# A change to a kernel

A Trainium2 kernel in raw Bass. Each change is traced through the code before it is run; then its result is given, and at the end why.

## The inputs

The reference program's inputs, by name, type and shape:

~~~text
x: float32 [4096, 128]
adj: float32 [4096, 4096]
L0_gnn_W1: float32 [128, 128]
L0_gnn_b1: float32 [128]
L0_gnn_W2: float32 [128, 128]
L0_gnn_b2: float32 [128]
L1_gnn_W1: float32 [128, 128]
L1_gnn_b1: float32 [128]
L1_gnn_W2: float32 [128, 128]
L1_gnn_b2: float32 [128]
L2_gnn_W: float32 [128, 128]
L3_gnn_weight: float32 [128, 128]
~~~

## The kernel

This version passes the check below. Parts that the changes do not touch are left out, as marked.

~~~python
# ... lines 1 to 3 stand in the diff
from contextlib import ExitStack
F32 = mybir.dt.float32
F32R = mybir.dt.float32r
U32 = mybir.dt.uint32
ACT = mybir.ActivationFunctionType
AX = mybir.AxisListType
N, D, P = 4096, 128, 128
PANELS = 4
PW = N // PANELS
KT = PW // P
PIECES = 16
JT = N // P // PIECES
BANK = 512
CH = PW // BANK
# ... lines 18 to 29 stand in the diff
    x_dram = {SUMS: x, NEAR: x, KNN: x, GCN2: nc.dram_tensor("x_after_0", [PANELS, P, KT * D], F32).ap(),
              HYPER: nc.dram_tensor("x_after_1", [PANELS, P, KT * D], F32).ap(),
              NORMED: nc.dram_tensor("x_after_2", [PANELS, P, KT * D], F32).ap()}
    scaled_rows = nc.dram_tensor("scaled_rows", [N, D], F32).ap()
    ctx = ExitStack()
    with ctx:
        def sem(name):
            return ctx.enter_context(nc.semaphore(name))
        arena_bytes = 211968
        ctx.enter_context(nc.sbuf_tensor("arena", [P, arena_bytes // 4], F32))
# ... lines 40 to 43 left out
        def place(name, shape, dtype):
            size = 4
            for s in shape:
                size *= s
            offset = top[0]
            top[0] += (size + 31) // 32 * 32
            assert top[0] <= base + arena_bytes, name
            return at_byte(name, shape, dtype, offset), offset
        raw, raw_at = place("raw", [RAW, JT, PW], F32)
        low = at_byte("low", [RAW, JT, PW], F32R, raw_at)
        high, high_at = place("high", [HI, JT, PW], F32R)
# ... lines 55 to 61 left out
        gathered = at_byte("gathered", [KT, TOP, D], F32, d_at)
        g_sum = at_byte("g_sum", [PW], F32, d_at)
        g_whole = at_byte("g_whole", [PW], F32, d_at + 4 * PW)
        t0, t0_at = place("t0", [PW], F32)
        t1, _ = place("t1", [PW], F32)
        t2, _ = place("t2", [PW], F32)
        a_sum = at_byte("a_sum", [JT, PW], F32, t0_at)
        xr, _ = place("xr", [PW], F32)
        w_names = ("w01", "w02", "w11", "w12", "w2", "w3")
        w = {n: place(n + "_sb", [D], F32)[0] for n in w_names}
        b02_bc, _ = place("b02_bc", [D], F32)
        b_cols, _ = place("b_cols", [3], F32)
        ident, _ = place("ident", [P], F32)
        ones, _ = place("ones", [P], F32)
        neg_half, _ = place("neg_half", [P], F32)
        ones_r, _ = place("ones_r", [P], F32R)
        z_tile_h = [place(f"z_tile_h{i}", [P], F32R)[0] for i in range(2)]
        z_tile_l = [place(f"z_tile_l{i}", [P], F32R)[0] for i in range(2)]
        top_v, _ = place("top_v", [KT, 8], F32)
        top_i, _ = place("top_i", [KT, 8], U32)
        near_i, _ = place("near_i", [N // P, TOP], U32)
        near_s, _ = place("near_s", [N // P, TOP], F32)
        ids, _ = place("ids", [KT, TOP], U32)
        dist, _ = place("dist", [KT, TOP], F32)
        a_rows, _ = place("a_rows", [N // P], F32)
        d_col, _ = place("d_col", [N // P], F32)
        s_col, _ = place("s_col", [N // P], F32)
# ... lines 89 to 94 stand in the diff
        ps = ctx.enter_context(nc.psum_tensor("ps", [P, 8 * BANK], F32))
        E0, E1 = 4 * BANK, 6 * BANK
        e0, e1 = ps[:, E0:E0 + PW], ps[:, E1:E1 + PW]
        def acc(p, lo=0, n=PW):
            return ps[:, bass.ds(p % 2 * PW + lo, n)]
        def part(t, p, n=PW):
            return t[:, bass.ds(p * n, n)]
        def rows(t):
# ... lines 103 to 108 stand in the diff
        raw_free = sem("raw_free")
        hi_ready, lo_dve, lo_pool = sem("hi_ready"), sem("lo_dve"), sem("lo_pool")
        acc_free = sem("acc_free")
        consts_in, consts_up = sem("consts_in"), sem("consts_up")
        xr_in, xr_used = sem("xr_in"), sem("xr_used")
# ... lines 114 to 116 left out
        def flag(name):
            if name not in S:
                S[name] = sem(name)
            return S[name]
        x_ready = {s: sem(f"x_ready{s}") for s in STREAMED}
        gathers = [sem(f"gathers{k}") for k in range(KT)]
        g_used = sem("g_used")
        x_stored = {s: sem(f"x_stored{s}") for s in (KNN, GCN2, HYPER, NORMED)}
        rows_stored = sem("rows_stored")
        def wait_apart(eng, which, value):
            eng.wait_ge(which, value)
            eng.sem_inc(flag("waited"), 1)
        class Chain:
            def __init__(self, eng, name, per):
                self.eng, self.sem, self.per = eng, flag(name), per
            def begin(self, p):
                self.p, self.k = p, 0
            def link(self, *ins, apart=False):
                for i in ins:
                    self.k += 1
                    i.then_inc(self.sem, 1)
                if apart:
                    wait_apart(self.eng, self.sem, self.per * self.p + self.k)
                else:
# ... lines 141 to 146 stand in the diff
            return RAW + PANELS * PIECES + piece(s, p, q) + 1
        def slot_use(s, p, q):
            return 16 * (2 * (4 * s + p) + q // RAW + 1)
        def low_count(s, p, q):
            mine = q in POOL_Q[s]
            n = sum(PANELS * (len(POOL_Q[r]) if mine else PIECES - len(POOL_Q[r])) for r in range(SMOOTH, s))
            each = len(POOL_Q[s]) if mine else PIECES - len(POOL_Q[s])
            rank = sum((r in POOL_Q[s]) == mine for r in range(q + 1))
# ... lines 155 to 162 left out
        def _(sp):
# ... lines 164 to 172 left out
        def _(pool):
            pool.memset(ident[:, :], 0.0).then_inc(consts_up, 1)
            pool.memset(ones[:, :], 1.0).then_inc(consts_up, 1)
            pool.memset(neg_half[:, :], -0.5).then_inc(consts_up, 1)
            pool.wait_ge(consts_up, 3)
            pool.affine_select(out=ident[:, :], in_=ident[:, :], compare_op=ALU.not_equal, fill=1.0,
# ... lines 179 to 191 stand in the diff
                if s == NORMED and q == 1:
                    pool.wait_ge(xr_in, 16 * xr_count(NORMED, p))
                    pool.wait_ge(flag("normed_acc"), 1 + p)
                    pool.tensor_tensor(rows(t1[:, :]), rows(xr[:, :]), bc(part(s_col, p, KT)), ALU.mult)\
                        .then_inc(flag("normed_sx"), 1)
            def panel(s, p, done, dp):
                for q in range(PIECES):
# ... lines 199 to 212 left out
            with pool.Fori(0, PANELS) as p:
                for k in range(KT):
# ... lines 215 to 218 left out
                    for n in range(TOP):
# ... lines 220 to 222 left out
                        ).then_inc(gathers[k], 16)
# ... lines 224 to 234 left out
        def _(act):
# ... lines 236 to 253 left out
            def store_x(s, p):
                act.wait_ge(flag(f"y_up{s}"), p + 1)
                dst = out if s == NORMED else x_dram[{KNN: GCN2, GCN2: HYPER, HYPER: NORMED}[s]]
                act.dma_start(dst[bass.ds(p, 1)].rearrange("o p n -> (o p) n"), t2[:, :]).then_inc(x_stored[s], 16)
            def read_acc(p, func=ACT.Copy, **kw):
                act.activation(t0[:, :], acc(p), func, **kw).then_inc(acc_free, 1)
            def finish(s, p, q):
                if q == 0 and s in XR_USERS:
                    load_x(s, p)
                if s == SUMS:
                    if q == 1:
                        act.wait_ge(flag("sums_shifted"), p + 1)
                        act.activation(c[:, 0:2, :], c[:, 0:2, :], ACT.Sqrt).then_inc(flag("sums_roots"), 1)
                    if q == 3:
                        act.wait_ge(flag("sums_dx"), p + 1)
                        act.activation(tiles(xh[0], p), rows(t2[:, :]), ACT.Copy).then_inc(flag("sums_xh"), 1)
                    if q == 4:
                        act.wait_ge(flag("sums_d_bc"), p + 1)
                        act.activation(part(d_bc, p, PW), ps[:, E0:E0 + PW], ACT.Copy).then_inc(flag("d_bc_up"), 1)
                if s == SMOOTH:
                    if q == 5:
                        act.wait_ge(flag("smooth_w"), p + 1)
                        act.activation(t1[:, :], e0, ACT.Identity, bias=b_cols[:, 0:1]).then_inc(flag("smooth_b"), 1)
                    if q == 7:
                        act.wait_ge(flag("smooth_z"), p + 1)
                        act.activation(part(zh, p, PW), t1[:, :], ACT.Copy).then_inc(flag("z_high"), 1)
                        act.activation(t2[:, :], t1[:, :], ACT.Square).then_inc(flag("z_square"), 1)
                    if q == 10:
                        act.wait_ge(flag("z_norms"), p + 1)
                        act.activation(part(h_rows, p, PW), e1, ACT.Copy).then_inc(flag("h_high"), 1)
                        act.activation(part(sq_col, p, KT), ps[:, E0:E0 + KT], ACT.Copy).then_inc(flag("sq_col_up"), 1)
                if s == NEAR:
# ... lines 286 to 292 left out
                    if q == 4:
                        act.wait_ge(flag("near_sums"), p + 1)
                        act.activation(c[:, 0, :], c[:, 0, :], ACT.Sqrt).then_inc(flag("near_roots"), 1)
                    if q == 7:
                        act.wait_ge(flag("near_dx"), p + 1)
                        act.activation(tiles(xh[0], p), rows(t0[:, :]), ACT.Copy).then_inc(flag("near_xh"), 1)
# ... lines 299 to 310 stand in the diff
                    if q == 1:
                        act.wait_ge(raw_free, consumed(s, p, PIECES - 1))
                        read_acc(p)
                    if q == 5:
                        act.wait_ge(flag("gcn1_w"), p + 1)
                        act.activation(t1[:, :], e0, ACT.Relu, bias=b_cols[:, 1:2]).then_inc(flag("gcn1_h"), 1)
                    if q == 9:
                        act.wait_ge(flag("gcn1_rows"), p + 1)
                        act.activation(tiles(xh[BUF[GCN2]], p), rows(e1), ACT.Copy).then_inc(flag("gcn1_xh"), 1)
                if s == GCN2:
                    if q == 1:
                        act.wait_ge(raw_free, consumed(s, p, PIECES - 1))
                        read_acc(p, ACT.Relu, bias=b_cols[:, 2:3])
                    if q == 5:
                        root(s, p)
                    if q == 6:
# ... lines 327 to 376 stand in the diff
                    if q == 4:
                        act.wait_ge(flag("normed_acc"), 1 + p + 1)
                        read_acc(p)
                    if q == 8:
# ... lines 381 to 383 left out
            def root(s, p):
                act.wait_ge(flag(f"var_up{s}"), p + 1)
                act.activation(c[:, 14, :], c[:, 14, :], ACT.Sqrt).then_inc(flag(f"root_up{s}"), 1)
            def rounded_x(s, p):
                src = {KNN: t2, GCN2: t1, HYPER: t0}[s]
                act.wait_ge(flag(f"new_x{s}"), p + 1)
                act.activation(tiles(xh[BUF[s + 1]], p), rows(src[:, :]), ACT.Copy).then_inc(flag(f"new_xh{s}"), 1)
# ... lines 391 to 402 left out
            def scores_out(p, q):
# ... lines 404 to 406 left out
                for r in range(2):
                    pair = q % 2 * 2 + r
                    act.wait_ge(flag("scores_up"), 4 * (KT * p + k) + pair + 1)
                    act.activation(scores[k % 2][:, pair * PW:(pair + 1) * PW], ps[:, pair * PW:(pair + 1) * PW],
                                   ACT.Copy).then_inc(flag("scores_out"), 1)
# ... lines 412 to 417 left out
            act.wait_ge(flag("searched"), 2 + N // P)
# ... lines 419 to 429 left out
        def _(dve):
            TT, TS, STT = dve.tensor_tensor, dve.tensor_scalar, dve.scalar_tensor_tensor
            sums = Chain(dve, "sums_dve", PIECES)
            near = Chain(dve, "near_dve", 3)
# ... lines 434 to 449 stand in the diff
                    dve.wait_ge(flag("sums_read"), 1 + p)
                    sums.begin(p)
                    ins = dve.tensor_copy(a_sum[:, :, :], raw[:, 0])
                else:
                    ins = TT(a_sum[:, :, :], a_sum[:, :, :], raw[:, q % RAW], ALU.add)
                ins.then_inc(raw_free, 1)
                dve.wait_ge(raw_free, RAW + PIECES * p + q + 1)
# ... lines 457 to 464 stand in the diff
                for j in range(JT):
                    n = JT * q + j
                    if n == 0:
# ... lines 468 to 478 stand in the diff
                ch = ln[s]
                ch.link(*[dve.bn_stats(stats[:, k, :], rows(src[:, :])[:, k, :]) for k in range(KT)], apart=True)
                ch.link(*[dve.bn_aggr(mv[:, k, :], stats[:, k, :]) for k in range(KT)])
                TS(c[:, 14, :], mv[:, :, 1], LN_EPS, None, ALU.add).then_inc(flag(f"var_up{s}"), 1)
            def normalise(s, p, src):
# ... lines 484 to 490 left out
                for k in range(KT):
                    last = TS(rows(t2[:, :])[:, k, :], rows(src[:, :])[:, k, :], mv[:, k, 0:1], c[:, 15, k:k + 1],
                              ALU.subtract, ALU.mult)
                    if k < KT - 1:
                        last.then_inc(flag(f"y_part{s}"), 1)
                dve.wait_ge(flag(f"y_part{s}"), (KT - 1) * (p + 1))
                last.then_inc(flag(f"y_up{s}"), 1)
# ... lines 498 to 502 left out
            def ratio(chain, src, lo, hi):
                chain.link(TS(c[:, lo, :], c[:, src, :], CLIP, None, ALU.min))
                chain.link(TS(c[:, hi, :], c[:, lo, :], 1.0, None, ALU.add),
                           TS(c[:, lo + 1, :], c[:, lo, :], -1.0, 1.0, ALU.mult, ALU.add))
                chain.link(dve.reciprocal(c[:, lo + 1, :], c[:, lo + 1, :]))
                return TT(c[:, hi, :], c[:, hi, :], c[:, lo + 1, :], ALU.mult)
            def finish(s, p, q):
                if s == SUMS:
                    if q == 0:
                        dve.wait_ge(flag("sums_read"), 1 + p + 1)
                        dve.tensor_copy(part(a_rows, p, KT), ps[:, E1:E1 + KT]).then_inc(flag("a_rows_up"), 1)
                        dve.tensor_copy(c[:, 0, :], ps[:, E1:E1 + KT]).then_inc(flag("a_rows_up"), 1)
                        TS(c[:, 1, :], ps[:, E1:E1 + KT], L3_EPS, None, ALU.add).then_inc(flag("sums_shifted"), 1)
                    if q == 2:
                        dve.wait_ge(flag("sums_roots"), p + 1)
                        dve.reciprocal(part(s_col, p, KT), c[:, 1, :]).then_inc(flag("s_col_up"), 1)
                        dve.reciprocal(part(d_col, p, KT), c[:, 0, :]).then_inc(flag("d_col_up"), 1)
# ... lines 520 to 529 left out
                if s == SMOOTH:
                    if q == 1:
                        dve.wait_ge(raw_free, consumed(s, p, PIECES - 1))
                        dve.wait_ge(flag("d_bc_up"), PANELS)
                        TT(t0[:, :], acc(p), part(d_bc, p, PW), ALU.mult).then_inc(acc_free, 1)
                    if q == 6:
                        dve.wait_ge(flag("smooth_b"), p + 1)
                        STT(t1[:, :], t1[:, :], 0.1, t1[:, :], ALU.mult, ALU.max).then_inc(flag("smooth_z"), 1)
# ... lines 538 to 541 left out
                    if q == 11:
                        dve.wait_ge(flag("h_high"), p + 1)
                        h = part(h_rows, p, PW)
                        TT(t2[:, :], e1, h.bitcast(F32), ALU.subtract).then_inc(flag("h_low"), 1)
                        dve.wait_ge(flag("h_low"), 2 * p + 1)
                        TS(t2[:, :], t2[:, :], ident[:, 1:2], None, ALU.mult).then_inc(flag("h_low"), 1)
                        dve.wait_ge(flag("h_low"), 2 * p + 2)
                        STT(h, h.bitcast(F32), ident[:, 0:1], t2[:, :], ALU.mult, ALU.add).then_inc(flag("h_up"), 1)
                if s == NEAR:
                    if q == 0:
# ... lines 552 to 555 left out
                        TS(dist[:, :, :], dist[:, :, :], 0.0, TINY, ALU.max, ALU.add).then_inc(flag("near_d2"), 1)
                        near.link(dve.tensor_copy(tiles(near_i, p), top_i[:, :, 0:TOP]))
                    if q == 3:
# ... lines 559 to 561 left out
                        TT(c[:, 0, :], c[:, 1, :], part(a_rows, p, KT), ALU.add).then_inc(flag("near_sums"), 1)
                    if q == 6:
                        dve.wait_ge(flag("near_roots"), p + 1)
                        dve.reciprocal(part(d2_col, p, KT), c[:, 0, :]).then_inc(flag("d2_col_up"), 1)
# ... lines 566 to 570 left out
                    if q == 8:
                        dve.wait_ge(flag("near_xh"), p + 1)
                        TT(tiles(xl[0], p), rows(t0[:, :]), tiles(xh[0], p).bitcast(F32), ALU.subtract)\
                            .then_inc(x_ready[KNN], 1)
                        dve.wait_ge(x_ready[KNN], p + 1)
                        dve.sem_inc(xr_used, 1)
# ... lines 577 to 598 stand in the diff
                        ch.begin(p)
                        ch.link(TT(rows(t1[:, :]), rows(e0), bc(part(d2_col, p, KT)), ALU.mult))
# ... lines 601 to 611 stand in the diff
                        dve.wait_ge(flag("gcn1_xh"), p + 1)
                        TT(tiles(xl[BUF[GCN2]], p), rows(e1), tiles(xh[BUF[GCN2]], p).bitcast(F32), ALU.subtract)\
                            .then_inc(x_ready[GCN2], 1)
                if s == GCN2:
                    if q == 4:
                        dve.wait_ge(flag("gcn2_rows"), p + 1)
                        dve.wait_ge(xr_in, 16 * xr_count(s, p))
                        ln[s].begin(p)
                        TT(t1[:, :], e0, xr[:, :], ALU.add).then_inc(xr_used, 1)
                        dve.wait_ge(xr_used, 1 + xr_count(s, p))
# ... lines 622 to 644 stand in the diff
                        mob.link(TT(c[:, 10, :], c[:, 10, :], c[:, 5, :], ALU.mult))
                        mob.link(TS(c[:, 10, :], c[:, 10, :], -1.0, 1.0, ALU.mult, ALU.add))
# ... lines 647 to 661 stand in the diff
                        hyp.link(TT(c[:, 2, :], c[:, 2, :], c[:, 3, :], ALU.subtract))
                        hyp.link(TT(c[:, 2, :], c[:, 2, :], c[:, 4, :], ALU.mult))
                        hyp.link(TT(c[:, 2, :], c[:, 2, :], c[:, 3, :], ALU.add))
                        hyp.link(dve.reciprocal(c[:, 2, :], c[:, 2, :]))
# ... lines 666 to 702 stand in the diff
                        hyp.end()
                        dve.wait_ge(xr_in, 16 * xr_count(s, p))
                        TT(t1[:, :], t1[:, :], xr[:, :], ALU.add).then_inc(xr_used, 1)
# ... lines 706 to 717 stand in the diff
                        dve.wait_ge(flag("normed_rows"), p + 1)
                        ch = ln[s]
                        ch.begin(p)
                        ch.link(TT(rows(t1[:, :]), rows(e0), bc(part(s_col, p, KT)), ALU.mult))
                        ch.link(TT(t1[:, :], t1[:, :], xr[:, :], ALU.add))
                        dve.sem_inc(xr_used, 1)
# ... lines 724 to 739 stand in the diff
                    finish(done, dp, q)
            for q in range(PIECES):
                add_piece(0, q)
            with dve.Fori(1, PANELS) as p:
                for q in range(PIECES):
# ... lines 745 to 766 left out
            dve.wait_ge(flag("searched"), 2 + N // P)
# ... lines 768 to 774 left out
            for q in range(PIECES):
                finish(NORMED, 3, q)
        @block.tensor
# ... lines 778 to 784 stand in the diff
                for i in range(CH):
                    last = mm(chunk(e0, i), weights[:, :], chunk(src, i), start=True, stop=True)
                last.then_inc(flag(name), 1)
            def by_tiles(name, dst, src, right):
                for k in range(KT):
                    last = mm(dst[:, k * D:(k + 1) * D], src[:, k * P:(k + 1) * P], right[:, :], start=True, stop=True)
                last.then_inc(flag(name), 1)
            def turned(name, dst, src):
                for k in range(KT):
                    last = pe.transpose(dst[:, k * D:(k + 1) * D], src[:, k * P:(k + 1) * P], ident[:, :])
                last.then_inc(flag(name), 1)
            def sums_down(name, col, *srcs):
                for k in range(KT):
                    for i, src in enumerate(srcs):
                        last = mm(ps[:, col + k:col + k + 1], src[:, k * P:(k + 1) * P], ones[:, 0:1],
                                  start=i == 0, stop=i == len(srcs) - 1)
                last.then_inc(flag(name), 1)
            def add_turned(name, p, src):
                for k in range(KT):
# ... lines 804 to 809 stand in the diff
                    pe.wait_ge(acc_free, evictions(s, p) - 2)
                if q % 4 == 0 and isinstance(p, int):
                    pe.wait_ge(x_ready[s], q // 4 + 1)
                pe.wait_ge(hi_ready, piece(s, p, q) + 1)
                for j in range(JT):
                    for x_part in (xh[b], xl[b]):
# ... lines 816 to 823 stand in the diff
                                  start=False, stop=(q, j) == (PIECES - 1, JT - 1) and not stays)
                last.then_inc(raw_free, 1)
            def finish(s, p, q):
                if s == SUMS:
                    if q == 4:
                        pe.wait_ge(flag("sums_diag"), p + 1)
                        for i in range(CH):
                            last = mm(chunk(e0, i), ones[:, :], chunk(xr, i), start=True, stop=True)
                        last.then_inc(flag("sums_d_bc"), 1)
                        pe.wait_ge(flag("sums_d_bc"), p + 1)
                        pe.sem_inc(xr_used, 1)
                if s == SMOOTH:
                    if q == 3:
                        pe.wait_ge(acc_free, evictions(s, p))
                        by_weights("smooth_w", t0, w["w01"])
                    if q == 9:
                        pe.wait_ge(flag("z_square"), p + 1)
                        for i in range(CH):
# ... lines 842 to 851 stand in the diff
                    if q == 3:
                        pe.wait_ge(acc_free, evictions(s, p))
                        by_weights("gcn1_w", t0, w["w11"])
                    if q == 7:
# ... lines 856 to 877 stand in the diff
                        add_turned("normed_acc", p, t1)
                    if q == 6:
                        pe.wait_ge(acc_free, evictions(s, p))
                        by_tiles("normed_rows", e0, t0, w["w3"])
            def panel(s, p, done, dp):
                for q in range(PIECES):
                    finish(done, dp, q)
                    product(s, p, q)
            def read_sums(p):
                pe.wait_ge(raw_free, RAW + PIECES * (p + 1))
# ... lines 888 to 900 left out
            with pe.Fori(0, PANELS) as p:
                for k in range(KT):
                    pe.wait_ge(flag("staged"), 2 * (KT * p + k + 1))
                    for i in range(8):
                        if i % CH == 0:
                            pe.wait_ge(flag("scores_out"), 4 * (KT * p + k) + i // CH + 1)
# ... lines 907 to 909 left out
                        last = mm(dst, z_tile_l[k % 2][:, :], chunk(zh, i), start=False, stop=False)
                        if i == 7:
                            last.then_inc(flag("staging_free"), 1)
                        last = mm(dst, ones_r[:, :], chunk(h_rows, i), start=False, stop=True)
                        if i % CH == CH - 1:
                            last.then_inc(flag("scores_up"), 1)
            pe.wait_ge(flag("scores_out"), 4 + 4 * N // P)
# ... lines 917 to 944 left out
~~~

## The check

Each version is built for the chip and then run in the instruction-level simulator with its race detector on. The run must end, and the outputs must be finite and agree with the reference within bounds. A version can fail by a data race, a semaphore race, a deadlock, NaN or inf, wrong values, a read of memory that it has not written, or a refusal by the build. The simulator fills memory that was never written with NaN and refuses most reads of bytes that still belong to an earlier tile.

## Change 1, to the kernel above

~~~diff
--- before.py
+++ after.py
@@ -1,3 +1,5 @@
+import math
+import numpy as np
 import concourse.bass as bass
 from concourse import mybir
 from concourse.alu_op_type import AluOpType as ALU
@@ -18,12 +20,15 @@
 RAW = 8
 HI = 4
 LN_EPS, L3_EPS, TOP = 1e-5, 1e-6, 4
-CLIP, MIN_NORM, TINY = 1.0 - 1e-5, 1e-15, 1e-10
+CLIP, MIN_NORM, TINY = float(np.float32(1.0 - 1e-5)), 1e-15, 1e-10
+ARTANH_CLIP = 0.5 * math.log((1.0 + CLIP) / (1.0 - CLIP))
 SUMS, SMOOTH, KNN, GCN1, GCN2, HYPER, NORMED = range(7)
 BUF = {SMOOTH: 0, KNN: 0, GCN1: 1, GCN2: 0, HYPER: 1, NORMED: 0}
 ZBUF = 1
 POOL_Q = {SMOOTH: (3, 7, 11, 15), KNN: (), GCN1: (3, 7, 11, 15), GCN2: (3, 7, 11, 15),
           HYPER: (0, 2, 4, 6, 8, 10, 12, 14), NORMED: (3, 7, 11, 15)}
+G_PE = (4, 6, 7, 9, 11, 13, 14)
+G_DVE = tuple(q for q in range(PIECES) if q not in G_PE)
 STREAMED = range(SMOOTH, NORMED + 1)
 NEAR = -1
 def build(nc, at, x, w01, b01, w02, b02, w11, b11, w12, b12, w2, w3, out):
@@ -89,6 +94,8 @@
         d2_col, _ = place("d2_col", [N // P], F32)
         sq_col, _ = place("sq_col", [N // P], F32)
         g_col, _ = place("g_col", [N // P], F32)
+        g_parts, _ = place("g_parts", [2 * N // P + P], F32R)
+        pick, _ = place("pick", [1], F32)
         stats, _ = place("stats", [KT, 6], F32)
         mv, _ = place("mv", [KT, 2], F32)
         c, _ = place("c", [16, KT], F32)
@@ -103,6 +110,8 @@
             return t.rearrange("p (t d) -> p t d", d=D)
         def tiles(t, p):
             return t[:, bass.ds(p * KT, KT), :]
+        def g_place(p):
+            return g_parts[:, bass.ds(p * (-2 * KT) + (PANELS - 1) * 2 * KT, 2 * KT)].rearrange("p (k i) -> p k i", i=2)
         def bc(t, n=D):
             return t.unsqueeze(2).to_broadcast([P, KT, n])
         loaded = [sem(f"loaded{i}") for i in range(RAW)]
@@ -141,6 +150,8 @@
                     self.eng.wait_ge(self.sem, self.per * self.p + self.k)
             def end(self):
                 assert self.k == self.per, (self.k, self.per)
+        def weighed(p, q):
+            return JT * (len(G_DVE) * p + sum(r <= q for r in G_DVE))
         def piece(s, p, q):
             return 16 * (4 * (s - SMOOTH) + p) + q
         def consumed(s, p, q):
@@ -179,13 +190,14 @@
                                base=0, pattern=[[-1, P]], channel_multiplier=1).then_inc(consts_up, 1)
             pool.tensor_copy(ones_r[:, :], ones[:, :]).then_inc(consts_up, 1)
             pool.sem_inc(flag("staging_free"), 2)
+            pool.memset(g_parts[:, 2 * N // P:].bitcast(F32), 0.0).then_inc(flag("g_padded"), 1)
             pool.sem_inc(g_used, KT)
             pool.wait_ge(consts_in, 16 * 10)
             def low_part(s, p, q):
                 slot = q % RAW
                 pool.wait_ge(hi_ready, piece(s, p, q) + 1)
-                if s == HYPER:
-                    pool.wait_ge(flag("g_sum_steps"), JT * PIECES * p + JT * (q + 1))
+                if s == HYPER and q in G_DVE:
+                    pool.wait_ge(flag("g_sum_steps"), weighed(p, q))
                 pool.tensor_tensor(low[:, slot], raw[:, slot], high[:, q % HI].bitcast(F32), ALU.subtract)\
                     .then_inc(lo_pool, 1)
             def finish(s, p, q):
@@ -299,12 +311,12 @@
                         act.dma_start(scaled_rows[bass.ds(p * PW, PW), :].rearrange("(t p) d -> p t d", p=P),
                                       rows(t0[:, :])).then_inc(rows_stored, 16)
                 if s == KNN:
-                    if q == 9:
+                    if q == 5:
                         act.wait_ge(flag("knn_acc"), p + 1)
                         read_acc(p)
-                    if q == 12:
+                    if q == 9:
                         root(s, p)
-                    if q == 13:
+                    if q == 10:
                         rounded_x(s, p)
                         store_x(s, p)
                 if s == GCN1:
@@ -327,50 +339,55 @@
                         act.wait_ge(flag(f"y_up{s}"), p + 1)
                         store_x(s, p)
                         act.activation(t1[:, :], t2[:, :], ACT.Square).then_inc(flag("gcn2_x_sq"), 1)
+                    if q == 7:
+                        act.wait_ge(flag("gcn2_x_norm"), p + 1)
+                        act.activation(c[:, 2, :], c[:, 0, :], ACT.Sqrt).then_inc(flag("gcn2_x_root"), 1)
                     if q == 8:
                         act.wait_ge(flag("gcn2_xt"), p + 1)
-                        act.activation(t0[:, :], e1, ACT.Copy).then_inc(flag("gcn2_xt_read"), 1)
+                        act.activation(t0[:, :], e0, ACT.Copy).then_inc(flag("gcn2_xt_read"), 1)
+                        act.wait_ge(flag("gcn2_ratio"), p + 1)
+                        act.activation(c[:, 5, :], c[:, 5, :], ACT.Ln).then_inc(flag("gcn2_ln"), 1)
                     if q == 10:
                         act.wait_ge(flag("gcn2_mx"), p + 1)
-                        act.wait_ge(flag("gcn2_x_norm"), p + 1)
                         act.activation(t1[:, :], e0, ACT.Square).then_inc(flag("gcn2_mx_sq"), 1)
+                    if q == 11:
                         act.wait_ge(flag("gcn2_mx_norm"), p + 1)
-                        act.activation(c[:, 2:4, :], c[:, 0:2, :], ACT.Sqrt).then_inc(flag("gcn2_roots"), 1)
-                    if q == 11:
-                        act.wait_ge(flag("gcn2_ratio"), p + 1)
-                        act.activation(c[:, 5, :], c[:, 5, :], ACT.Ln).then_inc(flag("gcn2_ln"), 1)
+                        act.activation(c[:, 3, :], c[:, 1, :], ACT.Sqrt).then_inc(flag("gcn2_mx_root"), 1)
+                    if q == 12:
                         act.wait_ge(flag("gcn2_arg"), p + 1)
                         act.activation(c[:, 5, :], c[:, 5, :], ACT.Tanh).then_inc(flag("gcn2_tanh"), 1)
+                    if q == 13:
+                        g_high = g_place(p)[:, :, 0]
+                        act.wait_ge(flag("gcn2_g"), p + 1)
+                        act.activation(g_high, part(g_col, p, KT), ACT.Copy)\
+                           .then_inc(flag("gcn2_g_high"), 1)
                         rounded_x(s, p)
                 if s == HYPER:
                     if q == 1:
                         act.wait_ge(raw_free, consumed(s, p, PIECES - 1))
                         read_acc(p)
-                    if q == 3:
-                        act.wait_ge(flag("hyper_rows"), p + 1)
+                        act.activation(t1[:, :], e1, ACT.Copy).then_inc(flag("den_rows_up"), 1)
+                    if q == 4:
+                        act.wait_ge(flag("hyper_den"), 1 + p + 1)
                         act.activation(t1[:, :], e0, ACT.Square).then_inc(flag("hyper_sq"), 1)
-                    if q == 4:
+                    if q == 5:
                         act.wait_ge(flag("hyper_norm"), p + 1)
                         act.activation(c[:, 0, :], c[:, 0, :], ACT.Sqrt).then_inc(flag("hyper_root"), 1)
-                    if q in (5, 7, 9):
-                        n = (q - 5) // 2
-                        act.wait_ge(flag("hyper_ratio"), 3 * p + n + 1)
+                    if q == 6:
+                        act.wait_ge(flag("hyper_ratio"), p + 1)
                         act.activation(c[:, 5, :], c[:, 5, :], ACT.Ln).then_inc(flag("hyper_ln"), 1)
-                    if q in (6, 8):
-                        n = (q - 6) // 2
-                        act.wait_ge(flag("hyper_arg"), 2 * p + n + 1)
-                        act.activation(c[:, 5, :], c[:, 5, :], ACT.Tanh).then_inc(flag("hyper_tanh"), 1)
-                    if q == 10:
+                    if q == 7:
                         act.wait_ge(flag("hyper_u"), p + 1)
                         act.activation(t0[:, :], t1[:, :], ACT.Square).then_inc(flag("hyper_u_sq"), 1)
+                    if q == 8:
                         act.wait_ge(flag("hyper_u_norm"), p + 1)
                         act.activation(c[:, 0, :], c[:, 0, :], ACT.Sqrt).then_inc(flag("hyper_u_root"), 1)
-                    if q == 11:
+                    if q == 9:
                         act.wait_ge(flag("hyper_un"), p + 1)
                         act.activation(c[:, 1, :], c[:, 0, :], ACT.Tanh).then_inc(flag("hyper_u_tanh"), 1)
-                    if q == 12:
+                    if q == 10:
                         root(s, p)
-                    if q == 13:
+                    if q == 11:
                         store_x(s, p)
                         rounded_x(s, p)
                 if s == NORMED:
@@ -434,16 +451,17 @@
             picks = Chain(dve, "picks_dve", TOP * KT)
             ln = {s: Chain(dve, f"norm_dve{s}", n) for s, n in
                   ((KNN, 2 + 2 * KT + 1), (GCN2, 2 * KT + 1), (HYPER, 2 * KT + 1), (NORMED, 2 + 2 * KT + 1))}
-            mob = Chain(dve, "mobius_dve", 16)
-            hyp = Chain(dve, "hyper_dve", 40)
+            mob = Chain(dve, "mobius_dve", 17)
+            hyp = Chain(dve, "hyper_dve", 23)
             dve.sem_inc(flag("searched"), 2)
             dve.sem_inc(acc_free, 2)
-            for which in (xr_used, *(flag(n) for n in ("normed_acc", "g_whole_up", "hyper_den", "sums_read"))):
+            for which in (xr_used, *(flag(n) for n in ("normed_acc", "g_whole_up", "hyper_den", "den_rows_up", "sums_read"))):
                 dve.sem_inc(which, 1)
             for which in (rows_stored, *x_stored.values()):
                 dve.sem_inc(which, 16)
             dve.wait_ge(consts_in, 16 * 10)
             dve.wait_ge(consts_up, 5)
+            TT(pick[:, :], ident[:, 0:1], ident[:, 1:2], ALU.add).then_inc(consts_up, 1)
             def add_piece(p, q):
                 dve.wait_ge(loaded[q % RAW], slot_use(SUMS, p, q))
                 if q == 0:
@@ -457,8 +475,8 @@
             def low_part(s, p, q):
                 slot = q % RAW
                 dve.wait_ge(hi_ready, piece(s, p, q) + 1)
-                if s == HYPER:
-                    dve.wait_ge(flag("g_sum_steps"), JT * PIECES * p + JT * (q + 1))
+                if s == HYPER and q in G_DVE:
+                    dve.wait_ge(flag("g_sum_steps"), weighed(p, q))
                 TT(low[:, slot], raw[:, slot], high[:, q % HI].bitcast(F32), ALU.subtract).then_inc(lo_dve, 1)
             def weigh_piece(p, q):
                 dve.wait_ge(hi_ready, piece(HYPER, p, q) + 1)
@@ -468,11 +486,11 @@
                         dve.wait_ge(flag("g_whole_up"), 1 + p)
                         ins = TS(g_sum[:, :], raw[:, 0, 0], g_col[:, 0:1], None, ALU.mult)
                     else:
-                        dve.wait_ge(flag("g_sum_steps"), JT * PIECES * p + n)
+                        dve.wait_ge(flag("g_sum_steps"), weighed(p, q) - JT + j)
                         ins = STT(g_sum[:, :], raw[:, q % RAW, j], g_col[:, n:n + 1], g_sum[:, :], ALU.mult, ALU.add)
                     ins.then_inc(flag("g_sum_steps"), 1)
-                if q == PIECES - 1:
-                    dve.wait_ge(flag("g_sum_steps"), JT * PIECES * (p + 1))
+                if q == G_DVE[-1]:
+                    dve.wait_ge(flag("g_sum_steps"), weighed(p, q))
                     dve.wait_ge(flag("hyper_den"), 1 + p)
                     dve.tensor_copy(g_whole[:, :], g_sum[:, :]).then_inc(flag("g_whole_up"), 1)
             def variances(s, p, src):
@@ -577,22 +595,22 @@
                 if s == KNN:
                     if q == 0:
                         picks.begin(p)
-                    if q < KT:
-                        dve.wait_ge(gathers[q], 16 * TOP * (p + 1))
-                        y = rows(t2[:, :])[:, q, :]
-                        if q == 0:
+                    for k in range(2 * q, min(2 * q + 2, KT)):
+                        dve.wait_ge(gathers[k], 16 * TOP * (p + 1))
+                        y = rows(t2[:, :])[:, k, :]
+                        if k == 0:
                             dve.wait_ge(x_stored[KNN], 16 + 16 * p)
                         for n in range(TOP):
-                            weight = near_s[:, bass.ds(p * KT + q, 1), n:n + 1].rearrange("p o k -> p (o k)")
+                            weight = near_s[:, bass.ds(p * KT + k, 1), n:n + 1].rearrange("p o k -> p (o k)")
                             if n == 0:
-                                picks.link(TS(y, gathered[:, q, 0, :], weight, None, ALU.mult))
+                                picks.link(TS(y, gathered[:, k, 0, :], weight, None, ALU.mult))
                             else:
-                                picks.link(STT(y, gathered[:, q, n, :], weight, y, ALU.mult, ALU.add))
+                                picks.link(STT(y, gathered[:, k, n, :], weight, y, ALU.mult, ALU.add))
                         dve.sem_inc(g_used, 1)
-                        if q == KT - 1:
+                        if k == KT - 1:
                             picks.end()
                             dve.sem_inc(flag("picked"), 1)
-                    if q == 11:
+                    if q == 8:
                         dve.wait_ge(flag("knn_rows"), p + 1)
                         dve.wait_ge(flag("knn_xb"), p + 1)
                         ch = ln[s]
@@ -601,11 +619,11 @@
                         ch.link(TT(t1[:, :], t1[:, :], xr[:, :], ALU.add))
                         dve.sem_inc(xr_used, 1)
                         variances(s, p, t1)
-                    if q == 12:
+                    if q == 9:
                         normalise(s, p, t1)
                         dve.wait_ge(flag(f"y_up{s}"), p + 1)
                         dve.sem_inc(flag(f"new_x{s}"), 1)
-                    if q == 13:
+                    if q == 10:
                         rest_of_x(s, p, t2)
                 if s == GCN1:
                     if q == 10:
@@ -622,23 +640,29 @@
                         variances(s, p, t1)
                     if q == 5:
                         normalise(s, p, t1)
-                    if q == 8:
+                    if q == 6:
                         dve.wait_ge(flag("gcn2_x_sq"), p + 1)
                         dve.tensor_reduce(out=c[:, 0, :], in_=rows(t1[:, :]), op=ALU.add, axis=AX.X)\
                            .then_inc(flag("gcn2_x_norm"), 1)
+                    if q == 7:
+                        mob.begin(p)
+                        dve.wait_ge(flag("gcn2_x_root"), p + 1)
+                        mob.link(TS(c[:, 2, :], c[:, 2, :], MIN_NORM, None, ALU.max))
+                        ratio(mob, 2, 8, 5).then_inc(flag("gcn2_ratio"), 1)
+                        mob.link(dve.reciprocal(c[:, 6, :], c[:, 2, :]))
+                    if q == 8:
+                        dve.wait_ge(flag("gcn2_ln"), p + 1)
+                        mob.link(STT(c[:, 6, :], c[:, 5, :], 0.5, c[:, 6, :], ALU.mult, ALU.mult))
                     if q == 10:
-                        mob.begin(p)
                         dve.wait_ge(flag("gcn2_mx_sq"), p + 1)
                         dve.tensor_reduce(out=c[:, 1, :], in_=rows(t1[:, :]), op=ALU.add, axis=AX.X)\
                            .then_inc(flag("gcn2_mx_norm"), 1)
-                        dve.wait_ge(flag("gcn2_roots"), p + 1)
-                        mob.link(TS(c[:, 2:4, :], c[:, 2:4, :], MIN_NORM, None, ALU.max))
-                        ratio(mob, 2, 8, 5).then_inc(flag("gcn2_ratio"), 1)
-                        mob.link(dve.reciprocal(c[:, 6:8, :], c[:, 2:4, :]))
-                        mob.link(TT(c[:, 6, :], c[:, 6, :], c[:, 3, :], ALU.mult))
                     if q == 11:
-                        dve.wait_ge(flag("gcn2_ln"), p + 1)
-                        STT(c[:, 5, :], c[:, 5, :], 0.5, c[:, 6, :], ALU.mult, ALU.mult).then_inc(flag("gcn2_arg"), 1)
+                        dve.wait_ge(flag("gcn2_mx_root"), p + 1)
+                        mob.link(TS(c[:, 3, :], c[:, 3, :], MIN_NORM, None, ALU.max))
+                        TT(c[:, 5, :], c[:, 3, :], c[:, 6, :], ALU.mult).then_inc(flag("gcn2_arg"), 1)
+                        mob.link(dve.reciprocal(c[:, 7, :], c[:, 3, :]))
+                    if q == 12:
                         dve.wait_ge(flag("gcn2_tanh"), p + 1)
                         mob.link(TT(c[:, 5, :], c[:, 5, :], c[:, 7, :], ALU.mult))
                         mob.link(TT(c[:, 10, :], c[:, 1, :], c[:, 5, :], ALU.mult))
@@ -647,15 +671,21 @@
                         mob.link(TS(c[:, 10, :], c[:, 10, :], 1e-5, None, ALU.max))
                         mob.link(dve.reciprocal(c[:, 10, :], c[:, 10, :]))
                         mob.link(TS(c[:, 10, :], c[:, 10, :], 2.0, None, ALU.mult))
-                        mob.link(TS(part(g_col, p, KT), c[:, 10, :], -1.0, None, ALU.add))
+                        TS(part(g_col, p, KT), c[:, 10, :], -1.0, None, ALU.add).then_inc(flag("gcn2_g"), 1)
                         mob.link(TT(c[:, 10, :], c[:, 10, :], c[:, 5, :], ALU.mult))
                         mob.end()
                         TT(rows(t1[:, :]), rows(e0), bc(c[:, 10, :]), ALU.mult).then_inc(flag(f"new_x{s}"), 1)
+                    if q == 13:
+                        spot = g_place(p)
+                        g_high, g_low = spot[:, :, 0], spot[:, :, 1]
+                        dve.wait_ge(flag("gcn2_g_high"), p + 1)
+                        TT(g_low, part(g_col, p, KT), g_high.bitcast(F32), ALU.subtract).then_inc(flag("gcn2_g_low"), 1)
+                        dve.wait_ge(flag("gcn2_g_low"), p + 1)
                         rest_of_x(s, p, t1)
                 if s == HYPER:
                     if q == 4:
                         hyp.begin(p)
-                        den = ps[:, E1:E1 + KT]
+                        den = acc(p, 0, KT)
                         dve.wait_ge(flag("hyper_den"), 1 + p + 1)
                         hyp.link(TS(c[:, 2, :], den, TINY, None, ALU.max), TS(c[:, 3, :], den, -TINY, None, ALU.min),
                                  TS(c[:, 4, :], den, 0.0, None, ALU.is_ge))
@@ -666,37 +696,31 @@
                         dve.wait_ge(flag("hyper_sq"), p + 1)
                         dve.tensor_reduce(out=c[:, 0, :], in_=rows(t1[:, :]), op=ALU.add, axis=AX.X)\
                            .then_inc(flag("hyper_norm"), 1)
+                    if q == 5:
                         dve.wait_ge(flag("hyper_root"), p + 1)
                         hyp.link(TT(c[:, 1, :], c[:, 0, :], c[:, 2, :], ALU.mult))
                         hyp.link(STT(c[:, 1, :], c[:, 1, :], -1.0, c[:, 1, :], ALU.mult, ALU.max))
-                        bounded(1)
+                        hyp.link(TS(c[:, 1, :], c[:, 1, :], MIN_NORM, None, ALU.max))
+                        ratio(hyp, 1, 8, 5).then_inc(flag("hyper_ratio"), 1)
+                        hyp.link(dve.reciprocal(c[:, 7, :], c[:, 1, :]))
+                        hyp.link(TT(c[:, 2, :], c[:, 2, :], c[:, 7, :], ALU.mult))
                     if q == 6:
-                        dve.wait_ge(flag("hyper_ln"), 3 * p + 1)
-                        TS(c[:, 5, :], c[:, 5, :], 0.25, None, ALU.mult).then_inc(flag("hyper_arg"), 1)
-                        dve.wait_ge(flag("hyper_tanh"), 2 * p + 1)
-                        scaled()
-                        bounded(1)
-                    if q == 8:
-                        dve.wait_ge(flag("hyper_ln"), 3 * p + 2)
-                        STT(c[:, 5, :], c[:, 5, :], 0.5, part(a_rows, p, KT), ALU.mult, ALU.mult)\
-                            .then_inc(flag("hyper_arg"), 1)
-                        dve.wait_ge(flag("hyper_tanh"), 2 * p + 2)
-                        scaled()
-                        hyp.link(STT(c[:, 1, :], c[:, 1, :], -1.0, c[:, 1, :], ALU.mult, ALU.max))
-                        bounded(1)
-                    if q == 10:
-                        dve.wait_ge(flag("hyper_ln"), 3 * p + 3)
-                        hyp.link(STT(c[:, 5, :], c[:, 5, :], 0.5, c[:, 7, :], ALU.mult, ALU.mult))
+                        dve.wait_ge(flag("hyper_ln"), p + 1)
+                        hyp.link(STT(c[:, 5, :], c[:, 5, :], 0.25, part(a_rows, p, KT), ALU.mult, ALU.mult))
+                        hyp.link(TS(c[:, 5, :], c[:, 5, :], ARTANH_CLIP, -ARTANH_CLIP, ALU.min, ALU.max))
                         hyp.link(TT(c[:, 2, :], c[:, 2, :], c[:, 5, :], ALU.mult))
                         hyp.link(TT(rows(t1[:, :]), rows(e0), bc(c[:, 2, :]), ALU.mult))
                         TS(t1[:, :], t1[:, :], 0.0, None, ALU.max).then_inc(flag("hyper_u"), 1)
+                    if q == 7:
                         dve.wait_ge(flag("hyper_u_sq"), p + 1)
                         dve.tensor_reduce(out=c[:, 0, :], in_=rows(t0[:, :]), op=ALU.add, axis=AX.X)\
                            .then_inc(flag("hyper_u_norm"), 1)
+                    if q == 8:
                         dve.wait_ge(flag("hyper_u_root"), p + 1)
                         TS(c[:, 0, :], c[:, 0, :], MIN_NORM, None, ALU.max).then_inc(flag("hyper_un"), 1)
                         dve.wait_ge(flag("hyper_un"), p + 1)
                         hyp.link(dve.reciprocal(c[:, 3, :], c[:, 0, :]))
+                    if q == 9:
                         dve.wait_ge(flag("hyper_u_tanh"), p + 1)
                         hyp.link(TT(c[:, 3, :], c[:, 3, :], c[:, 1, :], ALU.mult))
                         hyp.link(TT(rows(t1[:, :]), rows(t1[:, :]), bc(c[:, 3, :]), ALU.mult))
@@ -706,12 +730,12 @@
                         dve.wait_ge(xr_used, 1 + xr_count(s, p))
                         ln[s].begin(p)
                         variances(s, p, t1)
-                    if q == 12:
+                    if q == 10:
                         normalise(s, p, t1)
                         dve.wait_ge(flag(f"y_up{s}"), p + 1)
                         TT(rows(t0[:, :]), rows(t2[:, :]), bc(part(s_col, p, KT)), ALU.mult)\
                             .then_inc(flag(f"new_x{s}"), 1)
-                    if q == 14:
+                    if q == 11:
                         rest_of_x(s, p, t0)
                 if s == NORMED:
                     if q == 7:
@@ -724,16 +748,9 @@
                         variances(s, p, t1)
                     if q == 8:
                         normalise(s, p, t1)
-            def bounded(src):
-                hyp.link(TS(c[:, 6, :], c[:, src, :], MIN_NORM, None, ALU.max))
-                hyp.link(dve.reciprocal(c[:, 7, :], c[:, 6, :]))
-                ratio(hyp, 6, 8, 5).then_inc(flag("hyper_ratio"), 1)
-            def scaled():
-                hyp.link(TT(c[:, 5, :], c[:, 5, :], c[:, 7, :], ALU.mult))
-                hyp.link(TT(c[:, 2, :], c[:, 2, :], c[:, 5, :], ALU.mult), TT(c[:, 1, :], c[:, 1, :], c[:, 5, :], ALU.mult))
             def panel(s, p, done, dp):
                 for q in range(PIECES):
-                    if s == HYPER:
+                    if s == HYPER and q in G_DVE:
                         weigh_piece(p, q)
                     if q not in POOL_Q[s]:
                         low_part(s, p, q)
@@ -778,7 +795,7 @@
         def _(pe):
             mm = pe.matmul
             pe.wait_ge(consts_in, 16 * 10)
-            pe.wait_ge(consts_up, 5)
+            pe.wait_ge(consts_up, 6)
             def chunk(t, i):
                 return t[:, i * BANK:(i + 1) * BANK]
             def by_weights(name, src, weights):
@@ -804,6 +821,14 @@
                     last = mm(acc(p, k * P, P), src[:, k * P:(k + 1) * P], ident[:, :], start=False,
                               stop=k % (BANK // P) == BANK // P - 1)
                 last.then_inc(flag(name), 1)
+            def weigh(q, a, first=False, last=False):
+                for j in range(JT):
+                    n = JT * q + j
+                    at_col = 2 * ((PANELS - 1 - n // KT) * KT + n % KT)
+                    factors = g_parts[:, at_col:at_col + P]
+                    for i in range(CH):
+                        mm(chunk(e1, i), factors, chunk(a[:, j], i), start=first and j == 0,
+                           stop=last and j == JT - 1)
             def product(s, p, q):
                 b, slot, stays = BUF[s], q % RAW, s in (KNN, NORMED)
                 if q == 0 and not (s == SMOOTH and isinstance(p, int)):
@@ -816,8 +841,15 @@
                         for i in range(CH):
                             mm(acc(p, i * BANK, BANK), x_part[:, JT * q + j, :], chunk(high[:, q % HI, j], i),
                                start=(q, j) == (0, 0) and x_part is xh[b], stop=False)
+                if s == HYPER and q in G_PE:
+                    if q == G_PE[0]:
+                        pe.wait_ge(flag("g_padded"), 1)
+                        pe.wait_ge(flag("den_rows_up"), 1 + p)
+                    weigh(q, high[:, q % HI], first=q == G_PE[0])
                 by_pool, count = low_count(s, p, q)
                 pe.wait_ge(lo_pool if by_pool else lo_dve, count)
+                if s == HYPER and q in G_PE:
+                    weigh(q, low[:, slot], last=q == G_PE[-1])
                 for j in range(JT):
                     for i in range(CH):
                         last = mm(acc(p, i * BANK, BANK), xh[b][:, JT * q + j, :], chunk(low[:, slot, j], i),
@@ -842,10 +874,10 @@
                             mm(chunk(e1, i), neg_half[:, :], chunk(t2, i), start=True, stop=True)
                         sums_down("z_norms", E0, t2)
                 if s == KNN:
-                    if q == 8:
+                    if q == 4:
                         pe.wait_ge(flag("picked"), p + 1)
                         add_turned("knn_acc", p, t2)
-                    if q == 10:
+                    if q == 6:
                         pe.wait_ge(acc_free, evictions(s, p))
                         by_tiles("knn_rows", e0, t0, w["w02"])
                 if s == GCN1:
@@ -856,22 +888,27 @@
                         pe.wait_ge(flag("gcn1_h"), p + 1)
                         by_tiles("gcn1_rows", e1, t1, w["w12"])
                 if s == GCN2:
-                    if q == 3:
+                    if q == 2:
                         pe.wait_ge(acc_free, evictions(s, p))
                         turned("gcn2_rows", e0, t0)
-                    if q == 7:
+                    if q == 6:
                         pe.wait_ge(flag(f"y_up{s}"), p + 1)
-                        turned("gcn2_xt", e1, t2)
-                    if q == 9:
+                        turned("gcn2_xt", e0, t2)
+                    if q == 8:
                         pe.wait_ge(flag("gcn2_xt_read"), p + 1)
                         by_tiles("gcn2_mx", e0, t0, w["w2"])
                 if s == HYPER:
-                    if q == 0:
-                        pe.wait_ge(flag("g_whole_up"), 1 + p + 1)
-                        sums_down("hyper_den", E1, g_whole)
                     if q == 2:
                         pe.wait_ge(acc_free, evictions(s, p))
                         turned("hyper_rows", e0, t0)
+                        pe.wait_ge(flag("g_whole_up"), 1 + p + 1)
+                        pe.wait_ge(flag("den_rows_up"), 1 + p + 1)
+                        for k in range(KT):
+                            mm(acc(p, k, 1), g_whole[:, k * P:(k + 1) * P], ones[:, 0:1], start=True, stop=False)
+                            last = mm(acc(p, k, 1), t1[:, k * P:(k + 1) * P], pick[:, :], start=False, stop=True)
+                        last.then_inc(flag("hyper_den"), 1)
+                    if q == 6:
+                        pe.wait_ge(flag("hyper_norm"), p + 1)
                 if s == NORMED:
                     if q == 2:
                         pe.wait_ge(flag("normed_sx"), p + 1)
~~~

### Trace

1. Hunks in order.
- Imports; `CLIP` becomes a float32 value; `ARTANH_CLIP`, `G_PE`, `G_DVE` are new.
- `g_parts` (192 F32R columns), `pick` (1 column), `g_place`, `weighed`.
- Pool: pad memset with `g_padded`; the `g_sum_steps` wait only for `q in G_DVE`.
- ACT: KNN steps move to q 5, 9, 10; GCN2 is split over q 7 to 13 with `gcn2_g_high`; HYPER gains the `e1` copy to `t1` (`den_rows_up`) and one logarithm.
- DVE: chains 17 and 23, seed for `den_rows_up`, `pick`, `weigh_piece` only for `G_DVE`, KNN picks two per q, GCN2 `g_col` now at q 12, HYPER shortened, `den` in `acc(p)`.
- PE: `weigh` into `e1`, KNN at q 4 and 6, GCN2 at q 2, 6, 8 with `e0`, HYPER den in `acc(p)`, a `hyper_norm` wait.

2. Do the chains reach their constants? `mob`: q 7 has 1 + 4 (ratio) + 1 = 6, q 8 makes 7, q 11 makes 9. At q 12 there are TT, TT, TT, TS (13), max, reciprocal, times 2 (16), and the last TT (17). `g_col` is no longer linked. `hyp`: 3 + 4 = 7 at q 4; q 5 adds 1 + 1 + 1 + 4 + 1 + 1 for 16; q 6 adds 4 for 20; q 8 makes 21; q 9 makes 23. Both asserts hold.

3. `pick`: DVE waits `consts_up` 5, then adds columns 0 and 1 of `ident` and increments to 6; PE waits 6. The sixth increment is ordered after the first five, so a wait for 5 is met only by Pool's increments.

4. KNN. DVE at q 0 to 3 handles k = 0,1 up to 6,7; `picked` follows at q 3. PE waits for it at q 4, ACT reads the accumulator at q 5, PE waits `evictions` at q 6, DVE waits `knn_rows` at q 8. Each of these consumers stands at a later q than its producer, so no cycle appears here.

5. `g_parts` indices. `at_col = 2 * ((3 - n // 8) * 8 + n % 8)`. For q = 4, n = 8, 9: columns 32 and 34. For q = 9, n = 18: column 20. For q = 14, n = 29: column 10. The highest possible start is 62, ending at 190 of 192. `g_place(3)` is columns 0:16 and `g_place(0)` is 48:64. A 128-column read thus covers its own panel, earlier panels and zeros. Row 0 of the result is the high part and row 1 the low part, as `pick` selects.

6. Are those columns written before PE reads them? DVE waits `gcn2_g_low` before `rest_of_x`, which carries the new x to PE through `x_ready[HYPER]`. PE in panel 0 waits `pe.wait_ge(x_ready[s], q // 4 + 1)`: at q 4 for panel 1, q 8 for panel 2, q 12 for panel 3. `G_PE` uses panel 3 only at q 13 and 14. The pad has its `g_padded` wait. The PE side closes.

7. PE and `e1`. ACT copies `e1` after `raw_free` of the whole panel. The next panel's first `weigh`, at q 4, waits `den_rows_up` for `1 + p`, with seed 1 for p = 0. No PSUM bank is written while ACT reads it; the GCN2 transpose has moved to `e0`, where `gcn2_xt_read` guards the next matmul.

8. `den` in `acc(p)`: PE waits `evictions` and then writes columns 0 to 7. Each column's `start=True` clears its bank's bits, as the Trainium skill's PSUM page states; each column's second matmul follows its own start before the next start, so it adds correctly. DVE's reads precede `hyper_norm`, and PE waits for that at q 6 before reusing this half in a later panel.

9. Now the DVE half of the weighing. `weigh_piece(0, q)` reads `g_col[:, n:n + 1]`. `G_DVE` is 0, 1, 2, 3, 5, 8, 10, 12, 15. At q 0, n = 0, 1 are panel 0; at q 8, n = 16, 17 are panel 2; at q 12, n = 24, 25 are panel 3; at q 15, n = 30, 31 are panel 3.

10. Which step writes panel 3's `g_col`? It is `TS(part(g_col, p, KT), c[:, 10, :], -1.0, None, ALU.add).then_inc(flag("gcn2_g"), 1)`, now in `if q == 12` of the GCN2 finish. Before the change, the same write stood in `if q == 11`. The call of HYPER's first panel is in left-out lines, but the pattern is printed: `panel(s, p, done, dp)` finishes the previous panel, and the final `finish(NORMED, 3, q)` loop stands alone. PE's staged `x_ready` waits by q // 4 also fit GCN2 panel 3 being finished while HYPER panel 0 runs.

11. Order inside DVE's `panel` for q = 12: `weigh_piece(p, q)`, then `low_part` if not Pool's, then `finish(done, dp, q)`. So the weighing of piece 12 is issued before the finish of step 12. Does any wait hold it back? `weigh_piece` waits only `hi_ready` and `g_sum_steps`, here `weighed(0, 12) - 2 + j` = 14 and 15 out of 16 so far. `hi_ready` comes from ACT's high part, which does not wait for `g_col`. A wait for `gcn2_g` could not help either, as its producer is later on the same queue.

12. What does the read find? `g_col` is a separate `place`, and in the printed code only the q 12 line writes it, for columns 0 to 23 so far. Columns 24 to 31 were never written, so the simulator holds NaN there. `STT(g_sum, raw[...], g_col[:, 24:25], g_sum, mult, add)` gives NaN in every element of `g_sum`; column 25 does likewise. From there it goes to `g_whole` and into the `hyper_den` matmul. With the old q 11 write, the weighing at 12 came after. Only piece 12 is affected: 8 and 10 use panel 2, and 15 follows the write.

13. Deadlock around q 12: DVE is not blocked, since finish 12 needs only ACT's tanh; ACT 13 needs `gcn2_g`; DVE 13 needs `gcn2_g_high`. PE's wait at q 12 is met by DVE 13, within the four high slots.

14. Weighing. Nothing printed shows a build refusal; the new arena growth is 800 bytes and the total cannot be formed. The misordered read at piece 12 of HYPER's first panel occurs on every schedule, because both instructions are on one queue in the wrong order. It is a read of unwritten bytes, which would show as the NaN fill reaching `g_sum`. The forecast is NaN on the way, with the unwritten-read class as the near alternative.

Verdict before the run: it produces NaN or inf (chance of passing: 4 in 100).

### Result

The version read memory that it had not written, or went out of bounds.

~~~text
RuntimeError: Attempt to read data for sbuf tensor g_col_95 (id: 53) accessed memory that's uninitialized
~~~

## Trying a fix

Steps 10 to 12 found it: `g_col_95` is the `g_col` tile, read uninitialized in columns 24 and 25 by `weigh_piece(0, 12)`. Piece 12 belongs in `G_PE`, where PE's `x_ready` wait orders its factors. Piece 15, alone, stays behind the write.

~~~diff
--- before.py
+++ after.py
@@ -28,5 +28,5 @@
 POOL_Q = {SMOOTH: (3, 7, 11, 15), KNN: (), GCN1: (3, 7, 11, 15), GCN2: (3, 7, 11, 15),
           HYPER: (0, 2, 4, 6, 8, 10, 12, 14), NORMED: (3, 7, 11, 15)}
-G_PE = (4, 6, 7, 9, 11, 13, 14)
+G_PE = (4, 6, 7, 9, 11, 12, 13, 14)
 G_DVE = tuple(q for q in range(PIECES) if q not in G_PE)
 STREAMED = range(SMOOTH, NORMED + 1)
~~~

DVE then reads panel 3 of `g_col` only at piece 15, after its wait for `gcn2_g_high`. PE's piece 12 starts at `g_parts` columns 0 and 2, written before the fourth `x_ready`. `weighed` derives its counts from `G_DVE`, now eight pieces, 16 steps per panel, and first and last PE pieces stay 4 and 14. The remaining risk is a later fault in the new HYPER finish, which the stop may have hidden. Chance of passing: 80 in 100.

The patched version passed the check.

The run confirms that with piece 12 on PE the check passes; the patched version was not run on a chip. The patch cures the fault and adds no wait; the split becomes eight pieces each instead of nine and seven. The forecast says "DVE then reads panel 3 of `g_col` only at piece 15": the `TT` at q 13 that forms `g_low` reads it too, after the same wait. The fix text names columns 24 and 25; the message names no column, and by the code the run stopped at the first read, of column 24. That `rest_of_x` raises `x_ready[HYPER]`, on which the order of PE's factors rests, stands in left-out lines.

## Why change 1 failed

The deciding rule, that unwritten bytes may as a rule not be read, comes from the check and its message; the order comes from the code. In the kernel before the change, the write of panel 3's factors in the finish at q 11 preceded piece 12's weighing on the same queue, and its `mob.link` waited for the write to complete. On a chip the early read would take whatever the bytes held, so the sums could be wrong (not run).

The trace in hindsight. The cause was right, but the outcome named first was not. Steps 10 to 12 decided it. Step 12 says the `STT` "gives NaN in every element of `g_sum`"; the run stopped at a read of `g_col`. Step 14 says "The forecast is NaN on the way", and ranked the class that came as the near alternative. Step 1 says that HYPER on ACT gains "one logarithm"; it had three per panel and keeps one. Recounted and sound: chains 17 and 23, `weighed` giving 14 and 15, the nine `G_DVE` pieces, 800 bytes. Step 10 inferred the panel call from left-out lines, and step 11's claim about ACT's high part rested on left-out lines; the message and the patched version's pass agree with the first. That pass holds for the simulator, not for the chip.

To carry over. When a change moves a producer to a later step of an unrolled pipeline, check each consumer that the same engine issues between the producer's old place and its new one, and that each consumer on another engine still waits for it. Here the consumer was `weigh_piece`, which stands before `finish` at the same q, in the first panel, where the bytes are still unwritten.
